# Four transformer layers with attention, three mixture-of-experts stages and one MLP

A Trainium2 kernel in raw Bass, and a series of changes to it. Each change is traced through the code, then its result is given.

The kernel passes 2048 tokens of width 128, kept in `X`, through the eight stages of `ORDER`: attention stages a0 to a3 alternate with mixture-of-experts stages f0, f1, f3 and the MLP f2, each looping over four batches. PE forms the products in the eight PSUM banks `pb`, ACT copies banks out and applies Exp, Silu and Gelu, DVE does normalisation, routing and accumulation, and GpSimd and the sync queue prepare operands and move data. In the expert stages a hidden activation in `big` is divided into a float16 part `hh` and a remainder `hl`, and weights into `WH` and `WL`. Each engine runs its own program, and semaphores such as `up`, `act`, `hh` and `split`, compared with counts worked out from batch, tile and expert indices, order them.

## The inputs

The reference program's inputs, by name, type and shape:

~~~text
x: float32 [4, 512, 128]
ctx_1024: float32 [4, 32, 128]
mask_BxSxS2_ik1: int32 [4, 512, 32]
mask_BxS2_bk0: bool [4, 32]
L0_xattn_Wq: float32 [128, 128]
L0_xattn_bq: float32 [128]
L0_xattn_Wk: float32 [128, 128]
L0_xattn_bk: float32 [128]
L0_xattn_Wv: float32 [128, 128]
L0_xattn_bv: float32 [128]
L0_xattn_Wo: float32 [128, 128]
L0_xattn_bo: float32 [128]
L0_ffn_w_router: float32 [8, 128]
L0_ffn_w_gate: float32 [256, 128]
L0_ffn_w_down: float32 [8, 128, 256]
L1_xattn_Wq: float32 [128, 128]
L1_xattn_bq: float32 [128]
L1_xattn_Wk: float32 [128, 128]
L1_xattn_bk: float32 [128]
L1_xattn_Wv: float32 [128, 128]
L1_xattn_bv: float32 [128]
L1_ffn_Wg: float32 [128, 8]
L1_ffn_Ws1: float32 [128, 256]
L1_ffn_Ws3: float32 [128, 256]
L1_ffn_Ws2: float32 [256, 128]
L1_ffn_We1: float32 [8, 128, 256]
L1_ffn_We3: float32 [8, 128, 256]
L1_ffn_We2: float32 [8, 256, 128]
L2_xattn_q_w: float32 [128, 128]
L2_xattn_q_b: float32 [128]
L2_xattn_kv_w: float32 [128, 256]
L2_xattn_kv_b: float32 [256]
L2_xattn_proj_w: float32 [128, 128]
L2_xattn_proj_b: float32 [128]
L2_ffn_ln1_g: float32 [128]
L2_ffn_ln1_b: float32 [128]
L2_ffn_w1: float32 [512, 128]
L2_ffn_b1: float32 [512]
L2_ffn_ln2_g: float32 [512]
L2_ffn_ln2_b: float32 [512]
L2_ffn_w2: float32 [128, 512]
L2_ffn_b2: float32 [128]
L3_xattn_w_q: float32 [128, 128]
L3_xattn_b_q: float32 [128]
L3_xattn_w_k: float32 [128, 128]
L3_xattn_b_k: float32 [128]
L3_xattn_w_v: float32 [128, 128]
L3_xattn_b_v: float32 [128]
L3_xattn_w_o: float32 [128, 128]
L3_xattn_b_o: float32 [128]
L3_ffn_Wg: float32 [128, 12]
L3_ffn_Wup: float32 [12, 128, 512]
L3_ffn_bup: float32 [12, 512]
L3_ffn_Wdown: float32 [12, 512, 128]
L3_ffn_bdown: float32 [12, 128]
~~~

## The kernel

This version passes the check below. Parts that the changes do not touch are left out, as marked.

~~~python
import concourse.bass as bass
import numpy as np
from concourse import mybir
from contextlib import ExitStack
F32 = mybir.dt.float32
F16 = mybir.dt.float16
BF16 = mybir.dt.bfloat16
I32 = mybir.dt.int32
U32 = mybir.dt.uint32
U8 = mybir.dt.uint8
ALU = mybir.AluOpType
ACT = mybir.ActivationFunctionType
AX = mybir.AxisListType.X
P = 128
BATCHES, SEQ, KEYS = 4, 512, 32
TILES = SEQ // P
NTILES = BATCHES * TILES
HEADS, DEPTH = 16, 8
QUADS = 4
VCOLS = 36
E0, E1, E3 = 8, 8, 12
S1 = E1 + 1
AT_LAST = 2
BANK_LAST = 7
CAPACITY = -(-BATCHES * SEQ * 5 // (E0 * 4))
WSCALE = 64.0
EPS = 1e-5
MAGIC = float(0x5F3759DF)
W_GATE = 0
W_DOWN0 = W_GATE + 256
W_1 = W_DOWN0 + 2 * E0 * P
W_3 = W_1 + S1 * 256
W_2 = W_3 + S1 * 256
W_UP = W_2 + S1 * 256
W_DOWN3 = W_UP + E3 * 512
W_COLS = W_DOWN3 + E3 * 512
PIECE = 384
PIECES = W_COLS // PIECE
PIECES_L0 = -(-W_1 // PIECE)
PIECES_L1 = -(-W_UP // PIECE)
Q, K, V, O = 0, 1, 2, 3
ATT_AT = {0: 0, 1: 4, 2: 7, 3: 11}
C_BQ = {0: 0, 1: 2, 2: 4, 3: 6}
C_BK = {0: 1, 1: 3, 2: 5, 3: 7}
C_G1, C_B1, C_G2, C_B2, C_BUP = 8, 9, 10, 14, 18
C_COLS = C_BUP + 4 * E3
R_BV = {0: 0, 1: 128, 2: 256, 3: 384}
R_COLS = 512
B_O = {0: 0, 2: 128, 3: 256}
B_2, B_1 = 384, 512
B_COLS = 1024
K_ID, K_TRI, K_HEAD, K_QUAD, K_IOTA = 0, 128, 256, 272, 276
K_COLS = K_IOTA + 12
STAGES = 8
LN_COUNT = 16
class Chain:
    def __init__(self, eng, sem, per, rnd):
        self.eng, self.sem, self.per, self.rnd, self.at = eng, sem, per, rnd, 0
    def then(self, ins, between=None):
        self.at += 1
        ins.then_inc(self.sem, 1)
        if between:
            between()
        self.eng.wait_ge(self.sem, self.rnd * self.per + self.at)
    def done(self):
        assert self.at == self.per, (self.at, self.per)
def bcast(ap, axis, count):
    shape = list(ap.shape)
    shape.insert(axis, count)
    return ap.unsqueeze(axis).to_broadcast(shape)
def build(nc, x, ctx, attw, cols, rows, biases, router, moe_w, mlp_w, bdown, mask1, mask2, consts, out):
    stack = ExitStack()
    with stack:
        def sb(name, shape, dt=F32):
            return stack.enter_context(nc.sbuf_tensor(name, shape, dt))
        def sem(name):
            return stack.enter_context(nc.semaphore(name))
        def sems(prefix, *names):
            return {n: sem(f"{prefix}_{n}") for n in names}
        X = sb("X", [P, NTILES, P])
# ... lines 81 to 89 left out
        WH = sb("WH", [P, W_COLS], F16)
        WL = sb("WL", [P, W_COLS], F16)
# ... lines 92 to 149 left out
        qsum = sb("qsum", [P, 2])
        qs = sb("qs", [P, 4, 2])
        wq = mw
        pb = [stack.enter_context(nc.psum_tensor(f"pb{i}", [P, 512], F32)) for i in range(8)]
        hl_f = [hl[:, j, 0:2, :].bitcast(F32).rearrange("p a b -> p (a b)").rearrange("p (c t) -> p c t", t=P)
                for j in range(2)]
        ld = sems("ld", "first", "x0", "rows", "x", "att", "small", "const", "mlp", "m1", "m2", "bd", "stored")
        ld_w = [sem(f"ld_w{i}") for i in range(2)]
        w = sems("w", "raw_used")
        pre = sems("pre", "bias", "kT_mm", "kT", "v_mm", "v", "const", "kbd", "vbd", "dve", "abs", "abs_mm", "quant")
        shared = ("ln", "xn", "xT_mm", "xT", "q_mm", "q", "scores", "subbed", "exped", "pT_mm", "pT", "av",
                  "dve", "x")
        many = ("dve2", "normed", "oT_mm", "oT", "proj")
        heads_sems = sems("heads", *shared, *many)
        A = {0: heads_sems, 1: sems("single", *shared), 2: heads_sems, 3: heads_sems}
        ROUND0 = {0: 0, 1: 0, 2: BATCHES, 3: 2 * BATCHES}
        common = ("ln", "xn", "xT_mm", "xT", "xh", "xl", "route_mm", "diff", "gexp", "dve", "cw", "up", "act", "hh",
                  "split", "down", "acc", "x")
        own = {0: ("masks", "count_mm"), 1: ("prod",), 3: ("cwT_mm", "cwT", "bias_mm", "bias")}
        F = {l: sems(f"f{l}", *common, *own[l]) for l in (0, 1, 3)}
        M = sems("m", "ln", "xn", "ln2", "xn2", "xT_mm", "xT", "up", "gelu", "dve", "n", "nT_mm", "nT", "down", "x")
        block = stack.enter_context(nc.Block())
        XADD = {"a0": (A[0]["x"], 1, 0), "f0": (F[0]["x"], 1, 0), "a1": (A[1]["x"], 1, 0), "f1": (F[1]["x"], 1, 0),
                "a2": (A[2]["x"], 1, ROUND0[2]), "f2": (M["x"], 1, 0), "a3": (A[3]["x"], 1, ROUND0[3]),
                "f3": (F[3]["x"], 1, 0)}
        SET = {"a0": (A[0], 0), "f0": (F[0], 0), "a1": (A[1], 0), "f1": (F[1], 0), "a2": (A[2], ROUND0[2]),
               "f2": (M, 0), "a3": (A[3], ROUND0[3]), "f3": (F[3], 0)}
        NEXT = {"a0": "f0", "f0": "a1", "a1": "f1", "f1": "a2", "a2": "f2", "f2": "a3", "a3": "f3", "f3": None}
        def following(stage, b, more):
            return (stage, b + 1) if more else (NEXT[stage], 0)
        ORDER = ["a0", "f0", "a1", "f1", "a2", "f2", "a3", "f3"]
# ... lines 181 to 193 left out
        def _(sp):
# ... lines 195 to 198 left out
            sp.dma_start(col[:, :], cols).then_inc(ld["first"], 16)
            sp.dma_start(kc[:, :], consts).then_inc(ld["const"], 16)
            sp.dma_start(row[:, :], rows.to_broadcast([P, R_COLS])).then_inc(ld["rows"], 16)
            sp.dma_start(aw[:, 4:15, :], attw[:, 4:15, :]).then_inc(ld["att"], 16)
# ... lines 203 to 220 left out
        def _(pool):
            nc.gpsimd.memset(ones[:, :], 1.0).then_inc(pre["const"], 1)
            nc.gpsimd.memset(ones16[:, :], 1.0).then_inc(pre["const"], 1)
            nc.gpsimd.memset(onesb[:, :], 1.0).then_inc(pre["const"], 1)
            pool.wait_ge(ld["const"], 16)
            nc.gpsimd.tensor_copy(tri16[:, :], kc[:, K_TRI:K_TRI + P]).then_inc(pre["const"], 1)
            nc.gpsimd.memset(before[:, 0, :], 0.0).then_inc(pre["const"], 1)
            nc.gpsimd.memset(scale64[:, :], WSCALE).then_inc(pre["const"], 1)
            pool.wait_ge(pre["const"], 6)
            def keys_apart(l):
                pool.wait_ge(pre["kT"], l + 1)
                for b in range(BATCHES):
                    ins = nc.gpsimd.tensor_tensor(kbd[l][:, b, :, :], bcast(kT[:, l, b, :], 1, HEADS),
                                                  bcast(headm, 2, KEYS), ALU.mult)
                ins.then_inc(pre["kbd"], 1)
            keys_apart(0)
            keys_apart(3)
            def cut(n, at):
                dst = bass.ds((2 * at + n) * PIECE, PIECE)
                factor = scale64[:, :].to_broadcast([P, PIECE])
                pool.wait_ge(ld_w[n], 16 * (at + 1))
                nc.gpsimd.tensor_tensor(scaled[n][:, :], raw[n][:, :], factor, ALU.mult)
                nc.gpsimd.tensor_tensor(WH[:, dst], raw[n][:, :], factor, ALU.mult)
# ... lines 244 to 246 left out
            with pool.Fori(0, PIECES // 2) as i:
                cut(0, i)
                cut(1, i)
            pool.wait_ge(A[0]["x"], BATCHES)
            keys_apart(2)
            s = F[1]
            with pool.Fori(0, BATCHES) as b:
                for e in range(S1):
                    j, at = place(e)
                    pool.wait_ge(s["hh"], 2 * (S1 * b + e) + 2)
                    nc.gpsimd.tensor_tensor(hl[:, j, at:at + 2, :], big[:, j, at:at + 2, :], hh[:, j, at:at + 2, :],
                                            ALU.subtract).then_inc(s["split"], 1)
        @block.scalar
        def _(act):
            A_ = nc.scalar.activation
            act.wait_ge(ld["first"], 48)
            def key_copy(l):
                act.wait_ge(pre["kT_mm"], l + 1)
                A_(kT[:, l, :, :], pb[l % 2][:, 0:P].rearrange("p (b k) -> p b k", k=KEYS), ACT.Identity,
                   bias=col[:, C_BK[l]:C_BK[l] + 1]).then_inc(pre["kT"], 1)
            def turned(stage, b):
                if stage in (None, "f2"):
                    return
                s, r0 = SET[stage]
                act.wait_ge(s["xT_mm"], (b + r0) + 1)
                A_(xnT[:, :], pb[6][:, :], ACT.Copy).then_inc(s["xT"], 1)
                if stage[0] == "f":
                    A_(xh[:, b, :], pb[6][:, :], ACT.Copy).then_inc(s["xh"], 1)
            def query(stage, b):
                if stage is not None and stage[0] == "a":
                    s, r0 = SET[stage]
                    l = int(stage[1])
                    act.wait_ge(s["q_mm"], (b + r0) + 1)
                    A_(qT[:, :], pb[6][:, :], ACT.Identity, bias=col[:, C_BQ[l]:C_BQ[l] + 1]).then_inc(s["q"], 1)
            def heads(l):
                s, r0 = A[l], ROUND0[l]
                scale = 1.0 if l == 0 else float(np.float32(DEPTH ** -0.5))
                def ex(b, t):
                    act.wait_ge(s["subbed"], TILES * (b + r0) + t + 1)
                    A_(prob[t % 2], sub[t % 2].rearrange("p h k -> p (h k)"), ACT.Exp, scale=scale)\
                        .then_inc(s["exped"], 1)
# ... lines 288 to 293 left out
                def body(b, left):
                    after = following(f"a{l}", b, left > 0)
                    copy(b, 0)
                    copy(b, 1)
                    ex(b, 2)
                    turned(*after)
                    ex(b, 3)
                    query(*after)
                    copy(b, 2)
                    copy(b, 3)
                    if left:
                        ex(b + 1, 0)
                    act.wait_ge(s["oT_mm"], (b + r0) + 1)
                    A_(oT[:, :], pb[7][:, :], ACT.Copy).then_inc(s["oT"], 1)
                    if left:
                        ex(b + 1, 1)
                    elif l != 2:
                        route_exp(l, 0)
                if l == 0:
                    key_copy(0)
                    turned("a0", 0)
                    key_copy(1)
                    query("a0", 0)
# ... lines 317 to 324 left out
            def single():
                s = A[1]
                def body(b, left):
                    after = following("a1", b, left > 0)
                    act.wait_ge(s["subbed"], b + 1)
                    A_(s1a[:, :, :], s1b[:, :, :], ACT.Exp).then_inc(s["exped"], 1)
                    turned(*after)
                    act.wait_ge(s["pT_mm"], b + 1)
                    A_(p1T[:, :], pb[1][0:KEYS, :], ACT.Copy).then_inc(s["pT"], 1)
                    query(*after)
                    if not left:
                        route_exp(1, 0)
# ... lines 337 to 340 left out
            def route_exp(l, b):
                s = F[l]
                if l == 1:
                    act.wait_ge(s["route_mm"], b + 1)
                    A_(gexp[:, :, 0:E1], pb[6][:, 0:TILES * E1].rearrange("p (t e) -> p t e", e=E1), ACT.Exp,
                       scale=-1.0).then_inc(s["gexp"], 1)
                else:
                    n = E0 if l == 0 else E3
                    act.wait_ge(s["diff"], b + 1)
                    A_(gexp[:, :, 0:n], gate[:, :, 0:n], ACT.Exp).then_inc(s["gexp"], 1)
            def moe0():
                s = F[0]
                def hidden(b, first=False):
                    for c in range(2):
                        act.wait_ge(s["up"], 2 * b + c + 1)
                        A_(big[:, 0, c, :], pb[c][:, :], ACT.Silu, scale=1.0 / WSCALE).then_inc(s["act"], 1)
                    act.wait_ge(s["act"], 2 * b + 2)
                    if not first:
                        act.wait_ge(s["down"], TILES * b)
                    A_(hh[:, 0, 0:2, :], big[:, 0, 0:2, :], ACT.Copy).then_inc(s["hh"], 1)
                def body(b, more):
                    turned(*following("f0", b, more))
                    query(*following("f0", b, more))
                    if more:
                        route_exp(0, b + 1)
                        hidden(b + 1)
# ... lines 367 to 370 left out
            def moe1():
                s = F[1]
                def hidden(b, e, j, at=0):
                    g = S1 * b + e
                    for c in range(2):
                        act.wait_ge(s["up"], 4 * g + 2 * c + 1)
                        A_(big[:, j, at + c, :], pb[c][:, :], ACT.Silu, scale=1.0 / WSCALE).then_inc(s["act"], 1)
                    for c in range(2):
                        act.wait_ge(s["prod"], 2 * g + c + 1)
                        A_(hh[:, j, at + c, :], big[:, j, at + c, :], ACT.Copy).then_inc(s["hh"], 1)
                def pair(b, p, at=0):
                    hidden(b, 2 * p + 1, 1)
                    hidden(b, 2 * p + 2, 0, at)
                def body(b, more):
                    with act.Fori(0, 2) as p:
                        pair(b, p)
                    turned(*following("f1", b, more))
                    pair(b, 2)
                    query(*following("f1", b, more))
                    if more:
                        route_exp(1, b + 1)
                    pair(b, 3, AT_LAST)
                    if more:
                        hidden(b + 1, 0, 0)
                hidden(0, 0, 0)
                with act.Fori(0, BATCHES - 1) as b:
                    body(b, True)
                body(BATCHES - 1, False)
            def moe3():
                s = F[3]
                def hidden(b, e, j):
                    g = E3 * b + e
                    for c in range(4):
                        act.wait_ge(s["up"], 4 * g + c + 1)
                        A_(big[:, j, c, :], pb[c][:, :], ACT.Gelu, scale=1.0 / WSCALE,
                           bias=col[:, bass.ds(C_BUP + 4 * e + c, 1)]).then_inc(s["act"], 1)
                        if c >= 2:
                            act.wait_ge(s["act"], 4 * g + 2 * c - 2)
                            A_(hh[:, j, 2 * c - 4:2 * c - 2, :], big[:, j, 2 * c - 4:2 * c - 2, :], ACT.Copy)\
                                .then_inc(s["hh"], 1)
                def copy_cwT(b):
                    act.wait_ge(s["cwT_mm"], b + 1)
                    A_(cwT[:, :], pb[7][0:E3, :], ACT.Copy).then_inc(s["cwT"], 1)
                def pair(b, p):
                    hidden(b, 2 * p + 1, 1)
                    hidden(b, 2 * p + 2, 0)
                def body(b, more):
                    with act.Fori(0, 2) as p:
                        pair(b, p)
                    if more:
                        turned("f3", b + 1)
                    with act.Fori(2, 4) as p:
                        pair(b, p)
                    if more:
                        route_exp(3, b + 1)
                    pair(b, 4)
                    hidden(b, E3 - 1, 1)
                    if more:
                        copy_cwT(b + 1)
                        hidden(b + 1, 0, 0)
                hidden(0, 0, 0)
                copy_cwT(0)
                with act.Fori(0, BATCHES - 1) as b:
                    body(b, True)
                body(BATCHES - 1, False)
            def mlp():
                s = M
                def prep(b):
                    act.wait_ge(s["xT_mm"], b + 1)
                    A_(xnT[:, :], pb[6][:, :], ACT.Identity, scale=col[:, C_G1:C_G1 + 1],
                       bias=col[:, C_B1:C_B1 + 1]).then_inc(s["xT"], 1)
                def gelu(b, t, first=False):
                    act.wait_ge(s["up"], TILES * b + t + 1)
                    if not first:
                        act.wait_ge(s["n"], TILES * (b - 1) + t + 1)
                    A_(big[:, 1, t, :], pb[t][:, :], ACT.Gelu).then_inc(s["gelu"], 1)
                def affine(b, t):
                    act.wait_ge(s["nT_mm"], TILES * b + t + 1)
# ... lines 449 to 454 left out
                def body(b, left):
                    if left == 0:
                        query("a3", 0)
                    if left:
                        for t in range(TILES):
                            gelu(b + 1, t)
                    for t in range(TILES):
                        affine(b, t)
                    if left > 1:
                        prep(b + 2)
                    elif left:
                        turned("a3", 0)
# ... lines 467 to 479 left out
        def _(pe):
# ... lines 481 to 533 left out
            def heads(l):
                s, r0 = A[l], ROUND0[l]
                def scores(b, t, first=None):
                    if t == 0:
                        pe.wait_ge(s["q"], (b + r0) + 1)
                        if first:
                            pe.wait_ge(pre["kbd"], {0: 1, 3: 2, 2: 3}[l])
                    if t >= 2:
                        pe.wait_ge(s["subbed"], TILES * (b + r0) + t - 1)
                    ins = mm(pb[t % 2][:, :], qT[:, t * P:(t + 1) * P],
                             kbd[l][:, b, :, :].rearrange("p h k -> p (h k)"), start=True, stop=l != 2)
                    if l == 2:
                        ins = mm(pb[t % 2][:, :], onesb[:, :], m2b[:, b, :, :].rearrange("p h k -> p (h k)"),
                                 start=False, stop=True)
                    ins.then_inc(s["scores"], 1)
                def turn(b, t):
                    pe.wait_ge(s["exped"], TILES * (b + r0) + t + 1)
                    for c in range(QUADS):
                        ins = nc.tensor.transpose(pb[2 + t % 2][:, c * P:(c + 1) * P],
                                                  prob[t % 2][:, c * P:(c + 1) * P], ident)
                    ins.then_inc(s["pT_mm"], 1)
                def values(b, t):
                    pe.wait_ge(s["pT"], TILES * (b + r0) + t + 1)
                    if t >= 2:
                        pe.wait_ge(s["normed"], TILES * (b + r0) + t - 1)
                    for c in range(QUADS):
                        ins = mm(pb[4 + t % 2][:, c * VCOLS:(c + 1) * VCOLS], probT[t % 2][:, c, :],
                                 vbd[l][:, b, c, :], start=True, stop=True)
                    ins.then_inc(s["av"], 1)
                def project(b):
                    for i in range(2):
                        mm(pb[7][:, :], ones16[0:1, :], bcast(bias16[0:1, i, B_O[l]:B_O[l] + P], 1, TILES),
                           start=i == 0, stop=False)
                    for t in range(TILES):
                        ins = mm(pb[7][:, t * P:(t + 1) * P], oT[:, t * P:(t + 1) * P], aw[:, ATT_AT[l] + O, :],
                                 start=False, stop=t == TILES - 1)
                    ins.then_inc(s["proj"], 1)
                def turn_values(b):
                    pe.wait_ge(s["normed"], TILES * (b + r0) + TILES)
                    for t in range(TILES):
                        ins = nc.tensor.transpose(pb[7][:, t * P:(t + 1) * P], o[:, t, :], ident)
                    ins.then_inc(s["oT_mm"], 1)
                def scores_next(b, t):
                    pe.wait_ge(s["subbed"], TILES * (b + r0) + t - 1)
                    scores(b, t)
                def body(b, left):
                    after = following(f"a{l}", b, left > 0)
                    turn(b, 0)
                    scores(b, 2)
                    turn(b, 1)
                    scores(b, 3)
                    turn_normal(*after)
                    values(b, 0)
                    values(b, 1)
                    first_product(*after)
                    turn(b, 2)
                    turn(b, 3)
                    if left:
                        scores_next(b + 1, 0)
                    values(b, 2)
                    values(b, 3)
                    if left:
                        scores_next(b + 1, 1)
                    turn_values(b)
                    pe.wait_ge(s["oT"], (b + r0) + 1)
                    project(b)
                if l == 0:
                    keys(0)
                    vals(0)
                    pe.wait_ge(ld["const"], 16)
                    turn_normal("a0", 0)
                    keys(1)
                    first_product("a0", 0)
                    vals(1)
                    keys(2)
                    vals(2)
                    keys(3)
                    vals(3)
                    pe.wait_ge(pre["kT"], 4)
                if l == 2:
                    pe.wait_ge(pre["quant"], 4)
                scores(0, 0, True)
                scores(0, 1)
                if l == 0:
                    pe.wait_ge(pre["vbd"], 1)
                    pe.wait_ge(pre["bias"], 2)
                    pe.wait_ge(pre["const"], 6)
                with pe.Fori(0, BATCHES - 2) as b:
                    body(b, 2)
                body(BATCHES - 2, 1)
                body(BATCHES - 1, 0)
            def single():
                s = A[1]
                def body(b, more):
                    pe.wait_ge(s["q"], b + 1)
                    for t in range(TILES):
                        ins = mm(pb[0][:, t * KEYS:(t + 1) * KEYS], qT[:, t * P:(t + 1) * P],
                                 kT[:, 1, b, :], start=True, stop=True)
                    ins.then_inc(s["scores"], 1)
                    turn_normal(*following("a1", b, more))
                    pe.wait_ge(s["exped"], b + 1)
                    for t in range(TILES):
                        ins = nc.tensor.transpose(pb[1][0:KEYS, t * P:(t + 1) * P], s1a[:, t, :], ident)
                    ins.then_inc(s["pT_mm"], 1)
                    first_product(*following("a1", b, more))
                    pe.wait_ge(s["pT"], b + 1)
                    for t in range(TILES):
                        ins = mm(pb[4][:, t * P:(t + 1) * P], p1T[:, t * P:(t + 1) * P], v1[:, b, :],
                                 start=True, stop=True)
                    ins.then_inc(s["av"], 1)
# ... lines 644 to 646 left out
            def moe0():
# ... lines 648 to 650 left out
                def count(b):
                    pe.wait_ge(s["masks"], b + 1)
                    for t in range(TILES):
                        dst = pb[7][:, t * E0:(t + 1) * E0]
                        mm(dst, tri16[:, :], mask16[:, t, :], start=True, stop=False)
                        ins = mm(dst, ones16[:, :], before[:, t, :], start=False, stop=True)
                    ins.then_inc(s["count_mm"], 1)
                def up(b):
                    pe.wait_ge(s["xl"], b + 1)
                    for c in range(2):
                        pairs(pb[c][:, :], gate_w[c], (xh[:, b, :], xl[:, b, :]), True, True).then_inc(s["up"], 1)
                def down(b, t):
                    if t == 0:
                        pe.wait_ge(s["split"], b + 1)
                    if t == 1:
                        pe.wait_ge(s["cw"], b + 1)
                    if t >= 2:
                        pe.wait_ge(s["acc"], E0 * (TILES * b + t - 1))
                    for n in range(2):
                        for c in range(2):
                            at = W_DOWN0 + c * E0 * P + n * 512
                            tok = slice(t * P, (t + 1) * P)
                            ins = pairs(pb[2 + 2 * (t % 2) + n][:, :], (hh[:, 0, c, tok], hl[:, 0, c, tok]),
                                        (WH[:, at:at + 512], WL[:, at:at + 512]), c == 0, c == 1)
                    ins.then_inc(s["down"], 1)
                def body(b, more):
                    turn_normal(*following("f0", b, more))
                    down(b, 0)
                    down(b, 1)
                    first_product(*following("f0", b, more))
                    if more:
                        up(b + 1)
                    down(b, 2)
                    down(b, 3)
                    if more:
                        count(b + 1)
# ... lines 687 to 692 left out
                body(BATCHES - 1, False)
            def wpair(at, n=P):
                return WH[:, bass.ds(at, n)], WL[:, bass.ds(at, n)]
            def abs_totals():
                pe.wait_ge(pre["abs"], 1)
                mm(pb[7][:, 64:66], ones[:, :], qsum[:, :], start=True, stop=True).then_inc(pre["abs_mm"], 1)
            def moe1():
                s = F[1]
                def up(b, e, guard=True):
                    g = S1 * b + e
                    for c in range(2):
                        for i, base in enumerate((W_1, W_3)):
                            if guard and i:
                                pe.wait_ge(s["prod"], 2 * g + c - 1)
                            elif guard:
                                pe.wait_ge(s["act"], 2 * g + c - 1)
                            pairs(pb[2 * i + c][:, :], wpair(base + e * 256 + c * P),
                                  (xh[:, b, :], xl[:, b, :]), True, True).then_inc(s["up"], 1)
                def down(b, e, j, at=0, bank=None):
                    bank = 4 + j if bank is None else bank
                    pe.wait_ge(s["split"], S1 * b + e + 1)
                    for t in range(TILES):
                        tok = slice(t * P, (t + 1) * P)
                        for c in range(2):
                            ins = pairs(pb[bank][:, tok], (hh[:, j, at + c, tok], hl[:, j, at + c, tok]),
                                        wpair(W_2 + e * 256 + c * P), c == 0, c == 1)
                    ins.then_inc(s["down"], 1)
                def pair(b, p):
                    up(b, 2 * p + 1)
                    down(b, 2 * p, 0)
                    up(b, 2 * p + 2)
                    down(b, 2 * p + 1, 1)
                def body(b, more):
                    with pe.Fori(0, 2) as p:
                        pair(b, p)
                    up(b, 5)
                    turn_normal(*following("f1", b, more))
                    down(b, 4, 0)
                    up(b, 6)
                    down(b, 5, 1)
                    if not more:
                        abs_totals()
                    first_product(*following("f1", b, more))
                    pair(b, 3)
                    if more:
                        pe.wait_ge(s["xl"], b + 2)
                        up(b + 1, 0)
                    down(b, S1 - 1, 0, AT_LAST, BANK_LAST)
                pe.wait_ge(w["raw_used"], PIECES_L1)
                pe.wait_ge(s["xl"], 1)
                up(0, 0, guard=False)
                with pe.Fori(0, BATCHES - 1) as b:
                    body(b, True)
                body(BATCHES - 1, False)
            def moe3():
                s = F[3]
                def up(b, e, guard=True):
                    g = E3 * b + e
                    for c in range(4):
                        if guard:
                            pe.wait_ge(s["act"], 4 * g - 3 + c)
                        pairs(pb[c][:, :], wpair(W_UP + e * 512 + c * P),
                              (xh[:, b, :], xl[:, b, :]), True, True).then_inc(s["up"], 1)
                def down(b, e, j):
                    pe.wait_ge(s["split"], E3 * b + e + 1)
                    for t in range(TILES):
                        tok = slice(t * P, (t + 1) * P)
                        for c in range(4):
                            ins = pairs(pb[4 + j][:, tok], (hh[:, j, c, tok], hl[:, j, c, tok]),
                                        wpair(W_DOWN3 + e * 512 + c * P), c == 0, c == 3)
                    ins.then_inc(s["down"], 1)
                def turn_weights(b):
                    pe.wait_ge(s["cw"], b + 1)
                    for t in range(TILES):
                        ins = nc.tensor.transpose(pb[7][0:E3, t * P:(t + 1) * P], gate[:, t, :], ident)
                    ins.then_inc(s["cwT_mm"], 1)
                def bias(b):
                    pe.wait_ge(s["cwT"], b + 1)
                    for t in range(TILES):
                        ins = mm(pb[6][:, t * P:(t + 1) * P], cwT[:, t * P:(t + 1) * P], bd[:, :],
                                 start=True, stop=True)
                    ins.then_inc(s["bias_mm"], 1)
                def pair(b, p):
                    up(b, 2 * p + 1)
                    down(b, 2 * p, 0)
                    up(b, 2 * p + 2)
                    down(b, 2 * p + 1, 1)
                def body(b, more):
                    with pe.Fori(0, 2) as p:
                        pair(b, p)
                    if more:
                        turn_normal("f3", b + 1)
                    pair(b, 2)
                    if more:
                        first_product("f3", b + 1)
                    with pe.Fori(3, 5) as p:
                        pair(b, p)
                    up(b, E3 - 1)
                    if more:
                        turn_weights(b + 1)
                    down(b, E3 - 2, 0)
                    if more:
                        bias(b + 1)
                        up(b + 1, 0)
                    down(b, E3 - 1, 1)
                pe.wait_ge(w["raw_used"], PIECES)
                pe.wait_ge(pre["quant"], 3)
                pe.wait_ge(s["xl"], 1)
                up(0, 0, guard=False)
                pe.wait_ge(A[3]["x"], BATCHES + ROUND0[3])
                turn_weights(0)
                bias(0)
                with pe.Fori(0, BATCHES - 1) as b:
                    body(b, True)
                body(BATCHES - 1, False)
            def mlp():
                s = M
                def up(b, t):
                    if t == 0:
                        pe.wait_ge(s["xT"], b + 1)
                    for i in range(2):
                        mm(pb[t][:, :], ones16[0:1, :], bias16[0:1, i, B_1:B_1 + 512], start=i == 0, stop=False)
                    mm(pb[t][:, :], xnT[:, t * P:(t + 1) * P], wq[:, 0, :], start=False, stop=True)\
                        .then_inc(s["up"], 1)
                def turn(b, t):
                    pe.wait_ge(s["n"], TILES * b + t + 1)
                    if t >= 2:
                        pe.wait_ge(s["nT"], TILES * b + t - 1)
                    for c in range(4):
                        ins = nc.tensor.transpose(pb[4 + t % 2][:, c * P:(c + 1) * P],
                                                  big[:, 0, t, c * P:(c + 1) * P], ident)
                    ins.then_inc(s["nT_mm"], 1)
                def down(b, t):
                    dst = pb[7][:, t * P:(t + 1) * P]
                    for i in range(2):
                        mm(dst, ones16[0:1, :], bias16[0:1, i, B_2:B_2 + P], start=i == 0, stop=False)
                    pe.wait_ge(s["nT"], TILES * b + t + 1)
                    for c in range(4):
                        ins = mm(dst, hl_f[t % 2][:, c, :], wq[:, 1, c * P:(c + 1) * P],
                                 start=False, stop=c == 3)
                    ins.then_inc(s["down"], 1)
                def body(b, left):
                    if left == 0:
                        first_product("a3", 0)
                    if left:
                        for t in range(TILES):
                            up(b + 1, t)
                    for t in range(TILES):
                        turn(b, t)
                        if t:
                            down(b, t - 1)
                    down(b, TILES - 1)
                    if left > 1:
                        transposes(6, xn, s["xn2"], s["xT_mm"], b + 2)
                    elif left:
                        turn_normal("a3", 0)
                pe.wait_ge(pre["quant"], 2)
                transposes(6, xn, s["xn2"], s["xT_mm"], 0)
                for t in range(TILES):
# ... lines 852 to 862 left out
        def _(dve):
# ... lines 864 to 1183 left out
                    elif k == 10:
                        ins = nc.vector.reduce_sum(gsum[:, :], gtmp[:, :, :], AX)
                    elif k == 11:
                        ins = ts_(gmax[:, :], gsum[:, :], WSCALE, None, ALU.mult)
                    elif k == 12:
                        ins = nc.vector.reciprocal(gden[:, :], gmax[:, :])
                    else:
                        ins = tt(gate[:, :, :], gtmp[:, :, :], bcast(gden[:, :], 2, E3), ALU.mult)
                    ins.then_inc(F[3]["dve" if k < 13 else "cw"], 1)
            OTHER = {3: "abs", 11: "quant", 16: "quant", 17: "quant", 18: "quant"}
            def small_step(k):
                if k == 0:
                    dve.wait_ge(ld["mlp"], 16)
                elif k == 4:
                    dve.wait_ge(pre["abs_mm"], 1)
                elif k in (12, 17):
                    dve.wait_ge(pre["quant"], 1 if k == 12 else 2)
                elif k < 17:
                    dve.wait_ge(pre["dve"], sum(i not in OTHER for i in range(k)))
                t0, t1 = big[:, 1, 2, :], big[:, 1, 3, :]
                i = int(12 <= k < 17)
                sc, inv = qs[:, 1, i:i + 1], qs[:, 2, i:i + 1]
                if k < 2:
                    ins = stt(big[:, 1, 2 + k, :], mw[:, k, :], -1.0, mw[:, k, :], ALU.mult, ALU.max)
                elif k == 2:
                    ins = nc.vector.reduce_sum(qsum[:, :], big[:, 1, 2:4, :], AX)
# ... lines 1210 to 1228 left out
                else:
                    dve.wait_ge(ld["m2"], 16)
                    for b in range(BATCHES):
                        ins = ts_(m2b[:, b, :, :], bcast(m2[:, b, :], 1, HEADS), -1e30, None, ALU.mult)
                ins.then_inc(pre[OTHER.get(k, "dve")], 1)
            def moe0():
                s = F[0]
                def split(b):
                    dve.wait_ge(s["hh"], b + 1)
                    tt(hl[:, 0, 0:2, :], big[:, 0, 0:2, :], hh[:, 0, 0:2, :], ALU.subtract).then_inc(s["split"], 1)
                def aside(b, left, slot):
                    if slot < 6:
# ... lines 1241 to 1273 left out
                def body(b, left):
                    ln(b, left, *range(9))
                    dve.wait_ge(s["cw"], b + 1)
                    for t in range(TILES):
                        add(b, left, t)
                    add_batch(s, b, TILES * E0)
                    if left:
                        route0(b + 1, 20)
# ... lines 1282 to 1288 left out
            def moe1():
                s = F[1]
                def begin(b, first=False):
                    dve.wait_ge(s["cw"], b + 1)
                    nc.vector.tensor_copy(cw[:, :, 0:E1], gate[:, :, 0:E1])
# ... lines 1294 to 1297 left out
                def multiply(b, e):
                    j, at = place(e)
                    for c in range(2):
                        dve.wait_ge(s["act"], 2 * (S1 * b + e) + c + 1)
                        dve.wait_ge(s["up"], 4 * (S1 * b + e) + 2 * c + 2)
                        stt(big[:, j, at + c, :], pb[2 + c][:, :], 1.0 / WSCALE, big[:, j, at + c, :],
                            ALU.mult, ALU.mult).then_inc(s["prod"], 1)
                def body(b, more):
                    def aside(slot):
                        if slot < 17:
                            prep(*following("f1", b, more), slot)
                        elif more and slot == 20:
                            low_part(1, b + 1)
                        elif more and 30 <= slot < 42:
                            route1(b + 1, slot - 30)
                        elif not more and slot < 21:
                            small_step(slot - 17)
                        elif not more and 26 <= slot < 41:
                            small_step(slot - 22)
                        if not more and 28 <= slot < 45:
                            if slot == 43:
                                norm_free("a2", 0)
                            prep("a2", 1, slot - 28)
                    def weights(e):
                        if e < E1:
                            return lambda t: cw[:, t, e:e + 1]
                        return lambda t: 1.0 / (3.0 * WSCALE)
                    for e in range(S1):
                        last = e == S1 - 1
                        if not last:
                            multiply(b, e + 1)
                        elif more:
                            multiply(b + 1, 0)
                        add_expert(s, b, e, S1, BANK_LAST if last else 4 + e % 2, weights(e), aside, 5 * e)
                        aside(5 * e + 4)
                    add_batch(s, b, S1)
                    if more:
                        begin(b + 1)
# ... lines 1336 to 1340 left out
            def moe3():
                s = F[3]
                def begin(b, first=False):
                    nc.vector.tensor_copy(cw[:, :, 0:E3], gate[:, :, :])
                    if not first:
                        dve.wait_ge(s["x"], b)
                    dve.wait_ge(s["bias_mm"], b + 1)
                    nc.vector.tensor_copy(acc[:, :, :], pb[6][:, :].rearrange("p (t d) -> p t d", d=P))\
                        .then_inc(s["bias"], 1)
                    dve.wait_ge(s["bias"], b + 1)
                def split(b, e, j, half):
                    at = slice(2 * half, 2 * half + 2)
                    dve.wait_ge(s["hh"], 2 * (E3 * b + e) + half + 1)
                    ins = tt(hl[:, j, at, :], big[:, j, at, :], hh[:, j, at, :], ALU.subtract)
                    if half:
                        ins.then_inc(s["split"], 1)
                def body(b, more):
                    def aside(slot):
                        if not more:
                            return
                        if slot < 17:
                            prep("f3", b + 1, slot)
# ... lines 1363 to 1415 left out
                def body(b, left):
                    def ahead(step):
                        if left > 1:
                            prep2(b + 2, step)
                        else:
                            prep("a3", 0, step)
                    for t in range(TILES):
                        hidden_norm(b, t)
                        if left:
                            ahead(t)
                        else:
                            prep("a3", 1, t)
                    if not left:
                        prep("a3", 1, *range(4, 15))
                        norm_free("a3", 0)
                        prep("a3", 1, 15, 16)
                    if left:
                        statistics(b + 1, ahead, 34 if left > 1 else 17)
                    add(b)
# ... lines 1435 to 1498 left out
def kernel(**inputs):
# ... lines 1500 to 1503 left out
    args = [nc.dram_tensor(n, a.shape, mybir.dt.from_np(a.dtype), kind="ExternalInput").ap()
            for n, a in arrays.items()]
    out = nc.dram_tensor("out", (BATCHES * SEQ, P), F32, kind="ExternalOutput").ap()
# ... lines 1507 to 1510 left out
~~~

## The check

Each version is built for the chip and then run in the instruction-level simulator with its race detector on. The run must end, and the outputs must be finite and agree with the reference within bounds. A version can fail by a data race (a PSUM bank conflict among them), a semaphore race, a deadlock, NaN or inf, wrong values, a read of memory that it has not written, or a refusal by the build. The simulator fills memory that was never written with NaN and refuses most reads of bytes that still belong to an earlier tile.

## Change 1, to the kernel above

This one passes the check and is taken as given; some later changes start from it.

~~~diff
--- before.py
+++ after.py
@@ -165,7 +165,7 @@
         ROUND0 = {0: 0, 1: 0, 2: BATCHES, 3: 2 * BATCHES}
         common = ("ln", "xn", "xT_mm", "xT", "xh", "xl", "route_mm", "diff", "gexp", "dve", "cw", "up", "act", "hh",
                   "split", "down", "acc", "x")
-        own = {0: ("masks", "count_mm"), 1: ("prod",), 3: ("cwT_mm", "cwT", "bias_mm", "bias")}
+        own = {0: ("masks", "count_mm"), 1: ("prod",), 3: ("high", "cwT_mm", "cwT", "bias_mm", "bias")}
         F = {l: sems(f"f{l}", *common, *own[l]) for l in (0, 1, 3)}
         M = sems("m", "ln", "xn", "ln2", "xn2", "xT_mm", "xT", "up", "gelu", "dve", "n", "nT_mm", "nT", "down", "x")
         block = stack.enter_context(nc.Block())
@@ -398,7 +398,7 @@
                 body(BATCHES - 1, False)
             def moe3():
                 s = F[3]
-                def hidden(b, e, j):
+                def hidden(b, e, j, high=True):
                     g = E3 * b + e
                     for c in range(4):
                         act.wait_ge(s["up"], 4 * g + c + 1)
@@ -428,8 +428,8 @@
                     if more:
                         copy_cwT(b + 1)
                         hidden(b + 1, 0, 0)
+                copy_cwT(0)
                 hidden(0, 0, 0)
-                copy_cwT(0)
                 with act.Fori(0, BATCHES - 1) as b:
                     body(b, True)
                 body(BATCHES - 1, False)
@@ -797,10 +797,9 @@
                     down(b, E3 - 1, 1)
                 pe.wait_ge(w["raw_used"], PIECES)
                 pe.wait_ge(pre["quant"], 3)
-                pe.wait_ge(s["xl"], 1)
-                up(0, 0, guard=False)
                 pe.wait_ge(A[3]["x"], BATCHES + ROUND0[3])
                 turn_weights(0)
+                up(0, 0, guard=False)
                 bias(0)
                 with pe.Fori(0, BATCHES - 1) as b:
                     body(b, True)
~~~

## Change 2, on top of change 1

This one passes the check and is taken as given; some later changes start from it.

~~~diff
--- before.py
+++ after.py
@@ -22,6 +22,7 @@
 S1 = E1 + 1
 AT_LAST = 2
 BANK_LAST = 7
+BY_DVE = 9
 CAPACITY = -(-BATCHES * SEQ * 5 // (E0 * 4))
 WSCALE = 64.0
 EPS = 1e-5
@@ -156,7 +157,7 @@
         ld = sems("ld", "first", "x0", "rows", "x", "att", "small", "const", "mlp", "m1", "m2", "bd", "stored")
         ld_w = [sem(f"ld_w{i}") for i in range(2)]
         w = sems("w", "raw_used")
-        pre = sems("pre", "bias", "kT_mm", "kT", "v_mm", "v", "const", "kbd", "vbd", "dve", "abs", "abs_mm", "quant")
+        pre = sems("pre", "spread", "bias", "kT_mm", "kT", "v_mm", "v", "const", "kbd", "vbd", "dve", "abs", "abs_mm", "quant")
         shared = ("ln", "xn", "xT_mm", "xT", "q_mm", "q", "scores", "subbed", "exped", "pT_mm", "pT", "av",
                   "dve", "x")
         many = ("dve2", "normed", "oT_mm", "oT", "proj")
@@ -253,9 +254,10 @@
             with pool.Fori(0, BATCHES) as b:
                 for e in range(S1):
                     j, at = place(e)
-                    pool.wait_ge(s["hh"], 2 * (S1 * b + e) + 2)
-                    nc.gpsimd.tensor_tensor(hl[:, j, at:at + 2, :], big[:, j, at:at + 2, :], hh[:, j, at:at + 2, :],
-                                            ALU.subtract).then_inc(s["split"], 1)
+                    for c in range(2):
+                        pool.wait_ge(s["hh"], 2 * (S1 * b + e) + c + 1)
+                        nc.gpsimd.tensor_tensor(hl[:, j, at + c, :], big[:, j, at + c, :], hh[:, j, at + c, :],
+                                                ALU.subtract).then_inc(s["split"], 1)
         @block.scalar
         def _(act):
             A_ = nc.scalar.activation
@@ -404,7 +406,7 @@
                         act.wait_ge(s["up"], 4 * g + c + 1)
                         A_(big[:, j, c, :], pb[c][:, :], ACT.Gelu, scale=1.0 / WSCALE,
                            bias=col[:, bass.ds(C_BUP + 4 * e + c, 1)]).then_inc(s["act"], 1)
-                        if c >= 2:
+                        if high and c >= 2:
                             act.wait_ge(s["act"], 4 * g + 2 * c - 2)
                             A_(hh[:, j, 2 * c - 4:2 * c - 2, :], big[:, j, 2 * c - 4:2 * c - 2, :], ACT.Copy)\
                                 .then_inc(s["hh"], 1)
@@ -423,7 +425,8 @@
                         pair(b, p)
                     if more:
                         route_exp(3, b + 1)
-                    pair(b, 4)
+                    hidden(b, BY_DVE, 1, high=False)
+                    hidden(b, BY_DVE + 1, 0)
                     hidden(b, E3 - 1, 1)
                     if more:
                         copy_cwT(b + 1)
@@ -611,7 +614,7 @@
                     vals(3)
                     pe.wait_ge(pre["kT"], 4)
                 if l == 2:
-                    pe.wait_ge(pre["quant"], 4)
+                    pe.wait_ge(pre["spread"], 2)
                 scores(0, 0, True)
                 scores(0, 1)
                 if l == 0:
@@ -710,7 +713,7 @@
                                   (xh[:, b, :], xl[:, b, :]), True, True).then_inc(s["up"], 1)
                 def down(b, e, j, at=0, bank=None):
                     bank = 4 + j if bank is None else bank
-                    pe.wait_ge(s["split"], S1 * b + e + 1)
+                    pe.wait_ge(s["split"], 2 * (S1 * b + e) + 2)
                     for t in range(TILES):
                         tok = slice(t * P, (t + 1) * P)
                         for c in range(2):
@@ -796,7 +799,7 @@
                         up(b + 1, 0)
                     down(b, E3 - 1, 1)
                 pe.wait_ge(w["raw_used"], PIECES)
-                pe.wait_ge(pre["quant"], 3)
+                pe.wait_ge(pre["spread"], 2)
                 pe.wait_ge(A[3]["x"], BATCHES + ROUND0[3])
                 turn_weights(0)
                 up(0, 0, guard=False)
@@ -1189,14 +1192,14 @@
                     else:
                         ins = tt(gate[:, :, :], gtmp[:, :, :], bcast(gden[:, :], 2, E3), ALU.mult)
                     ins.then_inc(F[3]["dve" if k < 13 else "cw"], 1)
-            OTHER = {3: "abs", 11: "quant", 16: "quant", 17: "quant", 18: "quant"}
+            OTHER = {3: "abs", 11: "quant", 16: "quant", 17: "spread", 18: "spread"}
             def small_step(k):
                 if k == 0:
                     dve.wait_ge(ld["mlp"], 16)
                 elif k == 4:
                     dve.wait_ge(pre["abs_mm"], 1)
-                elif k in (12, 17):
-                    dve.wait_ge(pre["quant"], 1 if k == 12 else 2)
+                elif k == 12:
+                    dve.wait_ge(pre["quant"], 1)
                 elif k < 17:
                     dve.wait_ge(pre["dve"], sum(i not in OTHER for i in range(k)))
                 t0, t1 = big[:, 1, 2, :], big[:, 1, 3, :]
@@ -1311,7 +1314,9 @@
                             route1(b + 1, slot - 30)
                         elif not more and slot < 21:
                             small_step(slot - 17)
-                        elif not more and 26 <= slot < 41:
+                        elif not more and slot in (21, 22):
+                            small_step(slot - 4)
+                        elif not more and 26 <= slot < 39:
                             small_step(slot - 22)
                         if not more and 28 <= slot < 45:
                             if slot == 43:
@@ -1349,7 +1354,12 @@
                     dve.wait_ge(s["bias"], b + 1)
                 def split(b, e, j, half):
                     at = slice(2 * half, 2 * half + 2)
-                    dve.wait_ge(s["hh"], 2 * (E3 * b + e) + half + 1)
+                    if e == BY_DVE:
+                        dve.wait_ge(s["act"], 4 * (E3 * b + e) + 2 * half + 2)
+                        nc.vector.tensor_copy(hh[:, j, at, :], big[:, j, at, :]).then_inc(s["high"], 1)
+                        dve.wait_ge(s["high"], 2 * b + half + 1)
+                    else:
+                        dve.wait_ge(s["hh"], 2 * ((E3 - 1) * b + e - (e > BY_DVE)) + half + 1)
                     ins = tt(hl[:, j, at, :], big[:, j, at, :], hh[:, j, at, :], ALU.subtract)
                     if half:
                         ins.then_inc(s["split"], 1)
~~~

## Change 3, on top of change 1

~~~diff
--- before.py
+++ after.py
@@ -22,6 +22,7 @@
 S1 = E1 + 1
 AT_LAST = 2
 BANK_LAST = 7
+BY_DVE = 9
 CAPACITY = -(-BATCHES * SEQ * 5 // (E0 * 4))
 WSCALE = 64.0
 EPS = 1e-5
@@ -165,7 +166,7 @@
         ROUND0 = {0: 0, 1: 0, 2: BATCHES, 3: 2 * BATCHES}
         common = ("ln", "xn", "xT_mm", "xT", "xh", "xl", "route_mm", "diff", "gexp", "dve", "cw", "up", "act", "hh",
                   "split", "down", "acc", "x")
-        own = {0: ("masks", "count_mm"), 1: ("prod",), 3: ("high", "cwT_mm", "cwT", "bias_mm", "bias")}
+        own = {0: ("masks", "count_mm"), 1: ("prod",), 3: ("cwT_mm", "cwT", "bias_mm", "bias")}
         F = {l: sems(f"f{l}", *common, *own[l]) for l in (0, 1, 3)}
         M = sems("m", "ln", "xn", "ln2", "xn2", "xT_mm", "xT", "up", "gelu", "dve", "n", "nT_mm", "nT", "down", "x")
         block = stack.enter_context(nc.Block())
@@ -404,7 +405,7 @@
                         act.wait_ge(s["up"], 4 * g + c + 1)
                         A_(big[:, j, c, :], pb[c][:, :], ACT.Gelu, scale=1.0 / WSCALE,
                            bias=col[:, bass.ds(C_BUP + 4 * e + c, 1)]).then_inc(s["act"], 1)
-                        if c >= 2:
+                        if high and c >= 2:
                             act.wait_ge(s["act"], 4 * g + 2 * c - 2)
                             A_(hh[:, j, 2 * c - 4:2 * c - 2, :], big[:, j, 2 * c - 4:2 * c - 2, :], ACT.Copy)\
                                 .then_inc(s["hh"], 1)
@@ -423,7 +424,8 @@
                         pair(b, p)
                     if more:
                         route_exp(3, b + 1)
-                    pair(b, 4)
+                    hidden(b, BY_DVE, 1, high=False)
+                    hidden(b, BY_DVE + 1, 0)
                     hidden(b, E3 - 1, 1)
                     if more:
                         copy_cwT(b + 1)
@@ -1349,6 +1351,9 @@
                     dve.wait_ge(s["bias"], b + 1)
                 def split(b, e, j, half):
                     at = slice(2 * half, 2 * half + 2)
+                    if e == BY_DVE and half == 0:
+                        dve.wait_ge(s["act"], 4 * (E3 * b + e) + 4)
+                        nc.vector.tensor_copy(hh[:, j, :, :], big[:, j, :, :]).then_inc(s["hh"], 2)
                     dve.wait_ge(s["hh"], 2 * (E3 * b + e) + half + 1)
                     ins = tt(hl[:, j, at, :], big[:, j, at, :], hh[:, j, at, :], ALU.subtract)
                     if half:
~~~

For expert `BY_DVE` the vector engine copies all of `hh[:, j]` from `big` and adds 2 to `hh`, the scalar engine skips that copy, and `high` is removed. Two things are to be checked: whether a wait on `hh`, now raised by two engines, proves that the copy it stands for has landed, and whether `hh[:, j]` is free when the vector engine writes it.

Two increments by ACT for each of experts 0 to 8 bring `hh` to 18 in batch 0. For expert 9 DVE issues `tensor_copy(hh[:, j, :, :], big[:, j, :, :])`, which adds 2, and then waits for 2 * 9 + 0 + 1 = 19. Meanwhile ACT goes on to `hidden(b, BY_DVE + 1, 0)`, whose copies into `hh[:, 0]` raise the same semaphore. They need `up` of expert 10, and PE issues `up(b, 2 * p + 2)` ahead of `down(b, 2 * p + 1, 1)`, so nothing on that path waits for DVE's copy. ACT alone can take `hh` from 18 to 19.

The destination is free: `act` at 40 follows `up` of expert 9, issued after `down` of expert 7, and matmuls complete in program order.

The counter is what breaks. The Trainium skill's page "VectorE: DVE Perf Modes" says a same-engine read-after-write needs a semaphore, yet a value of 19 has two possible sources, so the subtraction may read `hh[:, 1]` before the copy lands. This is a semaphore race.

Verdict: it fails with a semaphore race.

Result: the version failed with a semaphore race.

~~~text
SemaphoreRace: DVE (I-9543) waits for semaphore $212 f3_hh >= 19, which can be met by DVE (I-9537) (incremented it to 20) and also by Activation (I-1460) (incremented it to 21): on hardware the wait may pass after either.
~~~

## Change 4, on top of change 2

~~~diff
--- before.py
+++ after.py
@@ -306,7 +306,7 @@
                     if left:
                         ex(b + 1, 0)
                     act.wait_ge(s["oT_mm"], (b + r0) + 1)
-                    A_(oT[:, :], pb[7][:, :], ACT.Copy).then_inc(s["oT"], 1)
+                    A_(oT[:, :], pb[6 if left else 7][:, :], ACT.Copy).then_inc(s["oT"], 1)
                     if left:
                         ex(b + 1, 1)
                     elif l != 2:
@@ -563,25 +563,26 @@
                         ins = mm(pb[4 + t % 2][:, c * VCOLS:(c + 1) * VCOLS], probT[t % 2][:, c, :],
                                  vbd[l][:, b, c, :], start=True, stop=True)
                     ins.then_inc(s["av"], 1)
-                def project(b):
+                def output_bias():
                     for i in range(2):
                         mm(pb[7][:, :], ones16[0:1, :], bcast(bias16[0:1, i, B_O[l]:B_O[l] + P], 1, TILES),
                            start=i == 0, stop=False)
+                def project(b):
+                    pe.wait_ge(s["oT"], (b + r0) + 1)
                     for t in range(TILES):
                         ins = mm(pb[7][:, t * P:(t + 1) * P], oT[:, t * P:(t + 1) * P], aw[:, ATT_AT[l] + O, :],
                                  start=False, stop=t == TILES - 1)
                     ins.then_inc(s["proj"], 1)
-                def turn_values(b):
+                def turn_values(b, bank):
                     pe.wait_ge(s["normed"], TILES * (b + r0) + TILES)
                     for t in range(TILES):
-                        ins = nc.tensor.transpose(pb[7][:, t * P:(t + 1) * P], o[:, t, :], ident)
+                        ins = nc.tensor.transpose(pb[bank][:, t * P:(t + 1) * P], o[:, t, :], ident)
                     ins.then_inc(s["oT_mm"], 1)
                 def scores_next(b, t):
                     pe.wait_ge(s["subbed"], TILES * (b + r0) + t - 1)
                     scores(b, t)
                 def body(b, left):
                     after = following(f"a{l}", b, left > 0)
-                    turn(b, 0)
                     scores(b, 2)
                     turn(b, 1)
                     scores(b, 3)
@@ -597,8 +598,14 @@
                     values(b, 3)
                     if left:
                         scores_next(b + 1, 1)
-                    turn_values(b)
-                    pe.wait_ge(s["oT"], (b + r0) + 1)
+                    if left:
+                        turn_values(b, 6)
+                        output_bias()
+                        turn(b + 1, 0)
+                    else:
+                        turn_values(b, 7)
+                        pe.wait_ge(s["oT"], (b + r0) + 1)
+                        output_bias()
                     project(b)
                 if l == 0:
                     keys(0)
@@ -621,6 +628,7 @@
                     pe.wait_ge(pre["vbd"], 1)
                     pe.wait_ge(pre["bias"], 2)
                     pe.wait_ge(pre["const"], 6)
+                turn(0, 0)
                 with pe.Fori(0, BATCHES - 2) as b:
                     body(b, 2)
                 body(BATCHES - 2, 1)
~~~

In `heads`, every batch but the last turns its values into `pb[6]`, writes the output bias to `pb[7]` before `oT` is awaited, and issues `turn(b + 1, 0)` before `project(b)`. Two things are to be checked: whether all readers of `pb[6]` and `pb[7]` have finished before each new write, and whether the moved `turn` leaves every wait between the queues satisfiable.

ACT reads `pb[6]` in `turned`, then in `query`, which raises `q`. PE waits for the next batch's `q` inside `scores_next(b + 1, 0)`, ahead of `turn_values(b, 6)`. ACT's `oT` copy reads `pb[6 if left else 7]`, and `project(b)` awaits `oT` before the next body's `turn_normal`. The first write to `pb[7]` used to be `turn_values`, behind `normed`; `output_bias()` stands behind that same wait, so earlier readers stay ordered as in the version it starts from. The last batch still awaits `oT` first. Both banks are read out in time.

`turn(b + 1, 0)` writes `pb[2]`, whose `pT` was awaited in `values(b, 2)`; the group open in `pb[7]` is another bank. Its `exped` comes from `ex(b + 1, 0)`, which ACT issues before waiting for `oT_mm` and which needs scores PE has already issued. `proj` already stood behind that `ex` through ACT's queue, so no circle is added. Tile 0 is turned once per batch: batch 0 before the loop, batches 1 to 3 from the preceding bodies.

Verdict: it passes the check.

Result: the version passed the check.

## Change 5, on top of change 2

~~~diff
--- before.py
+++ after.py
@@ -306,7 +306,7 @@
                     if left:
                         ex(b + 1, 0)
                     act.wait_ge(s["oT_mm"], (b + r0) + 1)
-                    A_(oT[:, :], pb[7][:, :], ACT.Copy).then_inc(s["oT"], 1)
+                    A_(oT[:, :], pb[6 if left else 7][:, :], ACT.Copy).then_inc(s["oT"], 1)
                     if left:
                         ex(b + 1, 1)
                     elif l != 2:
@@ -425,14 +425,13 @@
                         pair(b, p)
                     if more:
                         route_exp(3, b + 1)
-                    hidden(b, BY_DVE, 1, high=False)
-                    hidden(b, BY_DVE + 1, 0)
+                    pair(b, 4)
                     hidden(b, E3 - 1, 1)
                     if more:
                         copy_cwT(b + 1)
                         hidden(b + 1, 0, 0)
+                hidden(0, 0, 0)
                 copy_cwT(0)
-                hidden(0, 0, 0)
                 with act.Fori(0, BATCHES - 1) as b:
                     body(b, True)
                 body(BATCHES - 1, False)
@@ -563,25 +562,26 @@
                         ins = mm(pb[4 + t % 2][:, c * VCOLS:(c + 1) * VCOLS], probT[t % 2][:, c, :],
                                  vbd[l][:, b, c, :], start=True, stop=True)
                     ins.then_inc(s["av"], 1)
-                def project(b):
+                def output_bias():
                     for i in range(2):
                         mm(pb[7][:, :], ones16[0:1, :], bcast(bias16[0:1, i, B_O[l]:B_O[l] + P], 1, TILES),
                            start=i == 0, stop=False)
+                def project(b):
+                    pe.wait_ge(s["oT"], (b + r0) + 1)
                     for t in range(TILES):
                         ins = mm(pb[7][:, t * P:(t + 1) * P], oT[:, t * P:(t + 1) * P], aw[:, ATT_AT[l] + O, :],
                                  start=False, stop=t == TILES - 1)
                     ins.then_inc(s["proj"], 1)
-                def turn_values(b):
+                def turn_values(b, bank):
                     pe.wait_ge(s["normed"], TILES * (b + r0) + TILES)
                     for t in range(TILES):
-                        ins = nc.tensor.transpose(pb[7][:, t * P:(t + 1) * P], o[:, t, :], ident)
+                        ins = nc.tensor.transpose(pb[bank][:, t * P:(t + 1) * P], o[:, t, :], ident)
                     ins.then_inc(s["oT_mm"], 1)
                 def scores_next(b, t):
                     pe.wait_ge(s["subbed"], TILES * (b + r0) + t - 1)
                     scores(b, t)
                 def body(b, left):
                     after = following(f"a{l}", b, left > 0)
-                    turn(b, 0)
                     scores(b, 2)
                     turn(b, 1)
                     scores(b, 3)
@@ -597,8 +597,14 @@
                     values(b, 3)
                     if left:
                         scores_next(b + 1, 1)
-                    turn_values(b)
-                    pe.wait_ge(s["oT"], (b + r0) + 1)
+                    if left:
+                        turn_values(b, 6)
+                        output_bias()
+                        turn(b + 1, 0)
+                    else:
+                        turn_values(b, 7)
+                        pe.wait_ge(s["oT"], (b + r0) + 1)
+                        output_bias()
                     project(b)
                 if l == 0:
                     keys(0)
@@ -621,6 +627,7 @@
                     pe.wait_ge(pre["vbd"], 1)
                     pe.wait_ge(pre["bias"], 2)
                     pe.wait_ge(pre["const"], 6)
+                turn(0, 0)
                 with pe.Fori(0, BATCHES - 2) as b:
                     body(b, 2)
                 body(BATCHES - 2, 1)
~~~

In `heads`, non-final batches turn values into `pb[6]` and issue the next `turn` early, while the scalar queue's `moe3` returns to `pair(b, 4)` and to `hidden(0, 0, 0)` before `copy_cwT(0)`. Two things are to be checked: whether `pb[6]` has been read out before each new write, and whether writers and counts of `hh` for expert `BY_DVE` agree with `split`.

`scores_next(b + 1, 0)` makes PE wait for the next batch's `q`, which ACT raises after `turned` and `query` have read `pb[6]`; `turn_values(b, 6)` comes later on PE. `project(b)` awaits `oT`, the copy out of that bank, before the next body's `turn_normal`. The bank is read out before each write.

`pair(b, 4)` calls `hidden(b, 2 * p + 1, 1)` for expert 9 with the default `high=True`, so ACT copies into `hh[:, 1, 0:2, :]`. `split` keeps `if e == BY_DVE`, where DVE copies the same slice of `big` to the same place. In batch 0 both wait for `act` at 38: DVE by 4 * 9 + 2, ACT by `4 * g + 2 * c - 2` at c = 2.

ACT's third Gelu precedes its copy, so DVE can write first. ACT's links to DVE are `up` of expert 9, behind `down` of expert 7 and that expert's `split`, and `diff` in `route_exp(3, b + 1)`. ACT meets `diff` and the first two `up` counts of expert 9 before it raises `act` to 38, which DVE's copy awaits, and the third `up` stands behind no later `split`, so neither link covers that copy. The two writes of `hh` race. The counts also disagree, 24 increments a batch against waits built for 22, but expert 10 meets that later.

Verdict: it fails with a data race.

Result: the version failed with a data race.

~~~text
RaceCondition: Single-core race (core 0)
WRITE(hh) without proper synchronization with prior op WRITE(hh) which is DVE instruction #1857, but this WRITE is only synchronized with DVE instructions through #1853.
Prior Instruction I-9629 : DVE TensorCopy wait:S[f3_act]>=R[DVE_tmp_9626] out=[dt.float16@hh_set+2048:[[4096, 128], [1, 1024]]] in=[dt.float32@big_set+2048:[[4096, 128], [1, 1024]]]  update:S[f3_high]++1
Current Instruction I-1476 : ACT Activation wait:S[f3_act]>=R[Activation_tmp_1467] out=[dt.float16@hh_set+2048:[[4096, 128], [1, 1024]]] in=[dt.float32@big_set+2048:[[4096, 128], [1, 1024]], 0, 1, 0] func=ActivationFunctionType.Copy  update:S[f3_hh]++1
~~~

## Change 6, on top of change 1

~~~diff
--- before.py
+++ after.py
@@ -22,6 +22,7 @@
 S1 = E1 + 1
 AT_LAST = 2
 BANK_LAST = 7
+BY_DVE = 9
 CAPACITY = -(-BATCHES * SEQ * 5 // (E0 * 4))
 WSCALE = 64.0
 EPS = 1e-5
@@ -404,7 +405,7 @@
                         act.wait_ge(s["up"], 4 * g + c + 1)
                         A_(big[:, j, c, :], pb[c][:, :], ACT.Gelu, scale=1.0 / WSCALE,
                            bias=col[:, bass.ds(C_BUP + 4 * e + c, 1)]).then_inc(s["act"], 1)
-                        if c >= 2:
+                        if high and c >= 2:
                             act.wait_ge(s["act"], 4 * g + 2 * c - 2)
                             A_(hh[:, j, 2 * c - 4:2 * c - 2, :], big[:, j, 2 * c - 4:2 * c - 2, :], ACT.Copy)\
                                 .then_inc(s["hh"], 1)
@@ -423,13 +424,14 @@
                         pair(b, p)
                     if more:
                         route_exp(3, b + 1)
-                    pair(b, 4)
+                    hidden(b, BY_DVE, 1, high=False)
+                    hidden(b, BY_DVE + 1, 0)
                     hidden(b, E3 - 1, 1)
                     if more:
                         copy_cwT(b + 1)
                         hidden(b + 1, 0, 0)
+                hidden(0, 0, 0)
                 copy_cwT(0)
-                hidden(0, 0, 0)
                 with act.Fori(0, BATCHES - 1) as b:
                     body(b, True)
                 body(BATCHES - 1, False)
@@ -1349,7 +1351,12 @@
                     dve.wait_ge(s["bias"], b + 1)
                 def split(b, e, j, half):
                     at = slice(2 * half, 2 * half + 2)
-                    dve.wait_ge(s["hh"], 2 * (E3 * b + e) + half + 1)
+                    if e == BY_DVE and half == 0:
+                        dve.wait_ge(s["act"], 4 * (E3 * b + e) + 4)
+                        nc.vector.tensor_copy(hh[:, j, :, :], big[:, j, :, :]).then_inc(s["high"], 1)
+                        dve.wait_ge(s["high"], b + 1)
+                    elif e != BY_DVE:
+                        dve.wait_ge(s["hh"], 2 * ((E3 - 1) * b + e - (e > BY_DVE)) + half + 1)
                     ins = tt(hl[:, j, at, :], big[:, j, at, :], hh[:, j, at, :], ALU.subtract)
                     if half:
                         ins.then_inc(s["split"], 1)
~~~

The vector engine copies all of `hh[:, j]` for expert `BY_DVE` once per batch, counted by `high`, the scalar engine skips that copy, and `hidden(0, 0, 0)` again precedes `copy_cwT(0)`. Two things are to be checked: whether the waits on `act`, `high` and `hh` match the increments in every batch, and whether the scalar queue's startup order fits the tensor queue's.

ACT omits the two copies of expert 9, so it raises `hh` 22 times a batch. The new wait asks 22b + 19 for the first half of expert 10 and 22b + 22 for the second half of expert 11, exactly those copies. For expert 9 DVE waits for `act` at 4 * (12b + 9) + 4, its fourth Gelu, copies all of `hh[:, j]`, then waits for `high` at b + 1, raised once a batch by that copy. The buffer is free: the Gelu followed `up` of expert 9, issued after `down` of expert 7, and matmuls complete in program order. ACT's next write there, expert 11, needs an `up` behind `down` of expert 9, which awaits DVE's `split`. The counts agree.

At startup PE issues `turn_weights(0)`, `up(0, 0, guard=False)`, `bias(0)`. The first needs `cw`, whose `route_exp(3, 0)` ACT issued in `heads(3)`, before `moe3`. `hidden(0, 0, 0)` then gets its four `up` counts, and `copy_cwT(0)` finds `cwT_mm` raised and releases `bias(0)`. Every wait is met.

Verdict: it passes the check.

Result: the version passed the check.
